# A change to a kernel

A Trainium2 kernel in raw Bass. Each change is traced through the code before it is run; then its result is given, and at the end why.

## The inputs

The reference program's inputs, by name, type and shape:

~~~text
x: float32 [50000, 128]
src: int32 [25000]
dst: int32 [25000]
edge_attr_64: float32 [25000, 64]
L0_gnn_W: float32 [256, 128]
L0_gnn_b: float32 [128]
L1_gnn_W_node: float32 [128, 128]
L1_gnn_b_node: float32 [128]
L1_gnn_W_edge: float32 [64, 128]
L1_gnn_b_edge: float32 [128]
L1_gnn_W_att: float32 [384, 1]
L1_gnn_b_att: float32 [1]
L1_gnn_W_m1: float32 [320, 128]
L1_gnn_b_m1: float32 [128]
L1_gnn_W_m2: float32 [128, 128]
L1_gnn_b_m2: float32 [128]
L1_gnn_W_m3: float32 [128, 128]
L1_gnn_b_m3: float32 [128]
~~~

## The kernel

This version passes the check below. Parts that the changes do not touch are left out, as marked.

~~~python
from contextlib import ExitStack
import concourse.bass as bass
from concourse import mybir
F32 = mybir.dt.float32
I32 = mybir.dt.int32
U8 = mybir.dt.uint8
ALU = mybir.AluOpType
ACT = mybir.ActivationFunctionType
AX_X = mybir.AxisListType.X
P = 128
TPG = 4
GE = TPG * P
SLOTS = 4
# ... lines 14 to 17 left out
class Steps:
    def __init__(self, eng, sem):
        self.eng, self.sem, self.base, self.n = eng, sem, 0, 0
    def inc(self, ins):
        ins.then_inc(self.sem, 1)
        self.n += 1
    def wait(self, later=0):
        self.eng.wait_ge(self.sem, self.base + (self.n - later))
    def enter(self, i, per_body):
        self.before, self.per_body = self.base + self.n, per_body
        self.base, self.n = self.before + i * per_body, 0
    def leave(self, trips):
        assert self.n == self.per_body, (self.n, self.per_body)
        self.base, self.n = self.before + trips * self.per_body, 0
def ago(g, d):
    k, u = g
    back = -((u - d) // SLOTS)
    return k - back, u - d + SLOTS * back
def over(eng, signal, g, each=1):
    k, u = g
    if isinstance(k, int) and k < 0:
        return
    if isinstance(signal, list):
        eng.wait_ge(signal[u], each * (k + 1))
    else:
        eng.wait_ge(signal, k * SLOTS + (u + 1))
def in_steps(eng, groups, deep, step, steps=None, per_loop=0, ahead=0, before_drain=None):
    first = deep + SLOTS
    first += (groups - ahead - first) % SLOTS
    trips = (groups - ahead - first) // SLOTS
    def peeled(m):
        step((m // SLOTS, m % SLOTS), lambda d: 0 <= m - d < groups)
    for m in range(first):
        peeled(m)
    with eng.Fori(0, trips) as i:
        if steps:
            steps.enter(i, per_loop)
        for m in range(first, first + SLOTS):
            step((i + m // SLOTS, m % SLOTS), lambda d: True)
    if steps:
        steps.leave(trips)
    for m in range(groups - ahead, groups + deep):
        if m == groups - ahead and before_drain:
            before_drain()
        peeled(m)
def pipeline(eng, groups, stages, steps=None, per_loop=0, ahead=0, before_drain=None):
    def step(g, live):
        for lag, stage in stages:
            if live(lag):
                stage(ago(g, lag))
    in_steps(eng, groups, max(lag for lag, _ in stages), step, steps, per_loop,
             max(ahead, -min(lag for lag, _ in stages)), before_drain)
def gnn_kernel(nc, x, src, dst, edge_attr, W0, b0, W_node, b_node, W_edge, b_edge, W_att, b_att,
               W_m1, b_m1, W_m2, b_m2, W_m3, b_m3, out):
    N, C = x.shape
    E, DE = edge_attr.shape
    TILES = -(-E // GE) * TPG
    G = TILES // TPG
    EP = TILES * P
    HALF = TILES // 2
    TAIL = E - (TILES - 1) * P
    LAST = G - 1
    assert C == P and 0 < TAIL <= P and TILES % 2 == 0 and HALF <= P
    def number(g):
        return g[0] * SLOTS + g[1]
    def mirrored(g):
        return (LAST - g[1]) + g[0] * -SLOTS
    with ExitStack() as ctx:
        def sb(name, shape, dt=F32):
            return ctx.enter_context(nc.sbuf_tensor(name, shape, dt))
        def sem(name):
            return ctx.enter_context(nc.semaphore(name))
        def ring(name):
            return [sem(f"{name}{u}") for u in range(SLOTS)]
# ... lines 92 to 97 stand in the diff
        logit_dst_dram = nc.dram_tensor("logit_dst_dram", [1, EP], F32).ap()
        logit_src_dram = nc.dram_tensor("logit_src_dram", [1, EP], F32).ap()
        part_dram = nc.dram_tensor("part_dram", [G, P, GE], F32).ap()
        ident = sb("ident", [P, P])
        flip = sb("flip", [HALF, HALF])
        ones = sb("ones", [P, P])
# ... lines 104 to 107 left out
        w1_edge = sb("w1_edge", [DE + 1, P])
# ... lines 109 to 121 left out
        u_edge = sb("u_edge", [P, DE + 1])
        dst_row = sb("dst_row", [HALF, 2, P], I32)
        next_row = sb("next_row", [HALF, 2, P], I32)
        src_row = sb("src_row", [HALF, 2, P], I32)
        same_row = sb("same_row", [HALF, 2, P])
        mirror_row = sb("mirror_row", [HALF, 2, P])
# ... lines 128 to 133 stand in the diff
        idx_now = sb("idx_now", [P, 2, SLOTS, 3 * TPG], I32)
        big = sb("big", [P, EP])
        xs = sb("xs", [P, SLOTS, GE])
        xd = sb("xd", [P, SLOTS, GE])
        flags = sb("flags", [P, SLOTS, GE], U8)
        xn = sb("xn", [P, 2, 2 * GE])
        hs = sb("hs", [P, 2, GE])
        hd = sb("hd", [P, 2, GE])
        m_a = sb("m_a", [P, 2, GE])
        run = sb("run", [P, 2, GE])
        y_out = sb("y_out", [P, SLOTS, GE])
        ea = sb("ea", [P, SLOTS, TPG * DE])
# ... lines 146 to 149 left out
        l_row = sb("l_row", [1, SLOTS, GE])
        logits = sb("logits", [HALF, 2, 2, P])
# ... lines 152 to 156 left out
        var = sb("var", [P, 2, 2 * TPG])
        newton = sb("newton", [P, 2, 2, 2 * TPG])
        rstd = sb("rstd", [P, SLOTS, 2 * TPG])
        bank = [ctx.enter_context(nc.psum_tensor(f"bank{i}", [P, 512], F32)) for i in range(8)]
        s_fill = sem("s_fill")
        s_index = sem("s_index")
        s_weights = sem("s_weights")
        s_zeroed = sem("s_zeroed")
        s_ident0 = sem("s_ident0")
        s_ident = sem("s_ident")
        s_ones = sem("s_ones")
# ... lines 168 to 174 stand in the diff
        s_idxT = sem("s_idxT")
        s_idx = sem("s_idx")
        s_flags_dram = sem("s_flags_dram")
        s_wdiff = sem("s_wdiff")
        s_wT = sem("s_wT")
        s_wT_in = sem("s_wT_in")
        s_u = sem("s_u")
# ... lines 182 to 189 stand in the diff
        a_product = sem("a_product")
        a_edge = sem("a_edge")
        a_copied = sem("a_copied")
        a_normed = sem("a_normed")
# ... lines 194 to 197 left out
        a_max = sem("a_max")
        a_back = sem("a_back")
        a_y = sem("a_y")
        s_spilled = sem("s_spilled")
        s_staged = sem("s_staged")
        s_scattered = ring("s_scattered")
        s_flags = ring("s_flags")
        s_ea = ring("s_ea")
        s_ea_tail = sem("s_ea_tail")
        s_normed = sem("s_normed")
        s_turned = sem("s_turned")
        s_eaT = sem("s_eaT")
        s_hd = sem("s_hd")
        s_first = sem("s_first")
        s_part = sem("s_part")
        s_part_out = ring("s_part_out")
        s_run0 = sem("s_run0")
        b_gathered = ring("b_gathered")
        b_part = ring("b_part")
# ... lines 217 to 219 left out
        b_lout = ring("b_lout")
        b_first = sem("b_first")
        b_sum = sem("b_sum")
        b_logits = sem("b_logits")
# ... lines 224 to 228 left out
        s_logits0 = sem("s_logits0")
        s_logits_in = sem("s_logits_in")
# ... lines 231 to 245 left out
        c_flags = ring("c_flags")
        c_y = ring("c_y")
        c_alpha = sem("c_alpha")
        c_wm = sem("c_wm")
        c_sum = sem("c_sum")
        c_back = sem("c_back")
        c_out = sem("c_out")
        c_scattered = ring("c_scattered")
        def flat(a):
            return a.rearrange("(o n) -> o n", o=1)
        def column(a):
# ... lines 257 to 268 stand in the diff
        A_GATHERS = 2 * TPG * 16
        GATHERS = TPG * 16
# ... lines 271 to 367 stand in the diff
            pool.memset(src_row[:, :, :], 0).then_inc(s_fill, 1)
            pool.memset(ident[:, :], 0.0)
            pool.memset(flip[:, :], 0.0).then_inc(s_ident0, 1)
            pool.wait_ge(s_ident0, 1)
            pool.affine_select(out=ident[:, :], in_=ident[:, :], compare_op=ALU.not_equal, fill=1.0, base=0,
                               pattern=[[-1, P]], channel_multiplier=1)
            pool.affine_select(out=flip[:, :], in_=flip[:, :], compare_op=ALU.not_equal, fill=1.0,
                               base=-(HALF - 1), pattern=[[1, HALF]], channel_multiplier=1).then_inc(s_ident, 1)
# ... lines 376 to 388 stand in the diff
                c = table * TPG + j
                return bass.IndirectOffsetOnAxis(ap=idx_now[:, table // 2, u, c:c + 1], axis=0)
            def gather(u, buf, table, rows, done):
                for j in range(TPG):
                    pool.indirect_dma_start(tile(buf, u, j), None, rows, at(u, table, j),
                                            bounds_check=last_row, oob_is_err=False).then_inc(done[u], 16)
            def scatter(u, done):
# ... lines 396 to 432 stand in the diff
            st = Steps(dve, s_dve)
            dve.memset(zero_u8[:, :], 0)
            dve.memset(one_last[:, :], 0.0)
            dve.memset(eaT[DE:DE + 1, :, :], 1.0).then_inc(s_eaT_ones, 1)
            dve.memset(ones[:, :], 1.0).then_inc(s_ones, 1)
# ... lines 438 to 443 stand in the diff
            st.wait()
            dve.scalar_tensor_tensor(out=idx_row[:, 2, :, :], in0=same_row[:, :, :], scalar=float(SKIP),
                                     in1=dst_row[:, :, :], op0=ALU.mult, op1=ALU.add).then_inc(s_idx_rows, 1)
            dve.tensor_copy(same_u8[:, :, :], same_row[:, :, :]).then_inc(s_same, 1)
            for h in range(2):
                ins = dve.tensor_copy(mirror_row[:, h, :], same_row[:, h, ::-1])
            ins.then_inc(s_mirrored, 1)
            dve.memset(idx[:, G, :], 0)
            dve.wait_ge(s_idxT, 1)
            for table in range(3):
                dve.tensor_copy(idx[:, 0:G, table * TPG:(table + 1) * TPG],
                                bank[table][:, 0:TILES].rearrange("p (g j) -> p g j", j=TPG))
            dve.tensor_scalar(is_last[:, :, :], bank[2][:, 0:TILES].rearrange("p (g j) -> p g j", j=TPG),
                              float(SKIP), None, ALU.is_lt).then_inc(s_idx, 1)
            for h in range(2):
                ins = dve.tensor_copy(mirror_u8[:, 1 - h, :], bank[3][0:HALF, h * P:(h + 1) * P])
            ins.then_inc(s_mirror, 1)
            dve.wait_ge(s_weights, 16 * N_W)
            dve.wait_ge(s_eaT_ones, 1)
            dve.memset(one_last[:, DE:DE + 1], 1.0)
            dve.tensor_tensor(w0_dst[:, :], w0_dst[:, :], w0_src[:, :], ALU.subtract).then_inc(s_wdiff, 1)
            dve.wait_ge(s_wT, 1)
            dve.tensor_copy(wnT[:, :], bank[4][:, 0:P])
            dve.tensor_copy(weT[:, 0:DE], bank[5][:, 0:DE]).then_inc(s_wT_in, 1)
# ... lines 468 to 470 left out
            dve.tensor_copy(u_edge[:, :], bank[7][:, 0:DE + 1]).then_inc(s_u_in, 1)
            LN_LINKS = 10
# ... lines 473 to 476 left out
            def norm_links(slots, m, mask_of=None):
                n0, q = st.n, len(slots)
                st.wait()
                dve.sem_inc(s_link, 1)
# ... lines 481 to 487 left out
                st.wait()
                st.inc(dve.tensor_scalar(v, mv[:, u0:u0 + q, 0:m, 1], EPS, None, ALU.add))
                yield
                st.wait()
                st.inc(dve.tensor_scalar(y.bitcast(I32), v.bitcast(I32), -0.5, float(RSQRT_SEED), ALU.mult, ALU.add))
                yield
                st.wait()
# ... lines 495 to 497 left out
                st.wait()
                st.inc(dve.tensor_tensor(t, t, v, ALU.mult))
                yield
                st.wait()
                st.inc(dve.scalar_tensor_tensor(out=t, in0=t, scalar=-10.0 / 3, in1=t, op0=ALU.add, op1=ALU.mult))
                yield
                st.wait()
                st.inc(dve.scalar_tensor_tensor(out=y, in0=t, scalar=5.0, in1=w, op0=ALU.add, op1=ALU.mult))
                yield
                st.wait()
                st.inc(dve.scalar_tensor_tensor(out=t, in0=y, scalar=-0.5, in1=y, op0=ALU.mult, op1=ALU.mult))
                yield
                st.wait()
# ... lines 511 to 515 left out
                st.wait()
# ... lines 517 to 519 left out
            LN_STEPS = SLOTS + SLOTS // 2 * LN_LINKS
# ... lines 521 to 527 left out
            def applies(g, tiles_of, turned, normed):
                u, tiles = g[1], tiles_of(g)
# ... lines 530 to 536 left out
            def step(g, live, norm, tiles_of, turned, normed, others):
                chain = norm()
                next(chain, None)
                if live(2):
                    if not (g[1] % 2 and live(1)):
                        st.wait(1 if live(0) else 0)
# ... lines 543 to 552 left out
            def max_a(g):
                u, d = g[1], g[1] % 2
                over(dve, a_biased, g)
                over(dve, a_flags, g, 16)
                over(dve, a_back, ago(g, 2))
                over(dve, a_max, ago(g, 1))
                dve.tensor_tensor_scan(run[:, d, :], flags[:, u, :], m_a[:, d, :], run[:, 1 - d, GE - 1:GE],
                                       ALU.mult, ALU.max).then_inc(a_max, 1)
            def add_y(g):
                over(dve, a_back, g)
                over(dve, a_copied, g)
                dve.tensor_tensor(segment(number(g)), bank[6 + g[1] % 2][:, :], segment(number(g)), ALU.add
# ... lines 565 to 571 stand in the diff
                                  u_edge[:, 0:DE].rearrange("p (j d) -> p j d", j=1).broadcast_to([P, TPG, DE]),
                                  ALU.mult).then_inc(a_product, 1)
            def edge_logits(g):
                over(dve, a_product, g)
                dve.tensor_reduce(logits_edge[:, bass.ds(number(g) * TPG, TPG)], product[:, :, :], AX_X, ALU.add
                                  ).then_inc(a_edge, 1)
# ... lines 578 to 587 stand in the diff
                u, d = g[1], g[1] % 2
                over(dve, s_turned, g)
                over(dve, s_flags, g, 16)
                over(dve, s_first, ago(g, 2))
                over(dve, s_hd, ago(g, 1))
                dve.tensor_tensor_scan(hd[:, d, ::-1], flags[:, u, :], bank[d][:, ::-1],
                                       hd[:, 1 - d, 0:1], ALU.mult, ALU.max).then_inc(s_hd, 1)
            def last_of(g):
                return is_last[:, bass.ds(mirrored(g), 1), :].rearrange("p g j -> p (g j)")
            def step_s(g, live):
                step(g, live, lambda: norms(g, live, tiles_s, TPG, last_of), tiles_s, s_turned, s_normed,
# ... lines 599 to 604 left out
            def tiles_b(g):
                return [tile(xs, g[1], j) for j in range(TPG)]
            def sum_b(g):
                u, d = g[1], g[1] % 2
                over(dve, b_first, g)
                over(dve, b_part, g, 16)
                over(dve, b_g1, ago(g, 2))
                dve.tensor_tensor(hd[:, d, :], bank[2 + d][:, :], xd[:, u, :], ALU.add).then_inc(b_sum, 1)
            def step_b(g, live):
                if live(2):
                    st.wait()
                    for _ in applies(ago(g, 2), tiles_b, b_turned, b_normed):
# ... lines 617 to 622 stand in the diff
                    sum_b(ago(g, 4))
                for _ in chain:
                    pass
            def add_edge():
                dve.wait_ge(s_logits_in, 16 * 3)
                dve.wait_ge(s_edge_const, 1)
                dve.tensor_tensor(logits[:, 0, :, :], logits[:, 0, :, :], edge_rows[:, :, :], ALU.add
                                  ).then_inc(s_logits, 1)
            all_over(dve, s_first)
# ... lines 632 to 638 stand in the diff
                              ).then_inc(s_ladd, 1)
            dve.wait_ge(s_ladd, 1)
            dve.tensor_reduce(sm[0:HALF, 0:1], logits[:, 0, :, :].rearrange("t h p -> t (h p)"), AX_X, ALU.max
                              ).then_inc(s_max, 1)
            dve.wait_ge(s_maxT, 1)
            dve.tensor_reduce(mrow[:, 0:1], bank[0][0:1, 0:HALF], AX_X, ALU.max).then_inc(s_max1, 1)
            dve.wait_ge(s_maxb, 1)
            dve.tensor_scalar(sm[:, 1:2], bank[1][:, 0:1], -1.0, None, ALU.mult).then_inc(s_negmax, 1)
# ... lines 647 to 649 left out
            dve.tensor_copy(weights[:, :], bank[3][:, 0:TILES]).then_inc(s_exps_in, 1)
            all_over(dve, b_third)
            dve.memset(run[:, 1, GE - 1:GE], 0.0).then_inc(s_run0, 1)
            dve.wait_ge(s_run0, 3)
            def weigh(g):
# ... lines 655 to 657 left out
                dve.tensor_tensor(hd[:, d, :], segment(number(g)), bank[d][:, :], ALU.mult).then_inc(c_wm, 1)
            def sum_c(g):
                u, d = g[1], g[1] % 2
                over(dve, c_wm, g)
                over(dve, c_flags, g, 16)
                over(dve, c_back, ago(g, 2))
                over(dve, c_sum, ago(g, 1))
                dve.tensor_tensor_scan(run[:, d, :], flags[:, u, :], hd[:, d, :], run[:, 1 - d, GE - 1:GE],
                                       ALU.mult, ALU.add).then_inc(c_sum, 1)
            def add_out(g):
                u, d = g[1], g[1] % 2
# ... lines 669 to 676 stand in the diff
            def turn(dest, source, rows=P):
# ... lines 678 to 683 stand in the diff
                for h in range(2):
                    ins = pe.transpose(bank[table][:, h * HALF:(h + 1) * HALF], idx_row[:, table, h, :],
                                       ident[0:HALF, 0:HALF])
            pe.wait_ge(s_mirrored, 1)
            for h in range(2):
                ins = pe.matmul(bank[3][0:HALF, h * P:(h + 1) * P], flip[:, :], mirror_row[:, h, :],
# ... lines 690 to 692 left out
            pe.transpose(bank[4][:, 0:P], wn[:, :], ident[:, :])
            pe.transpose(bank[5][:, 0:DE], we[:, :], ident[0:DE, 0:DE]).then_inc(s_wT, 1)
# ... lines 695 to 704 left out
            def turn_a(g):
# ... lines 706 to 709 left out
                turn(bank[2 + d], lambda j: tile(xn, d, TPG + j)).then_inc(a_turned, 1)
# ... lines 711 to 723 left out
            def turn_s(g):
# ... lines 725 to 730 left out
                turn(bank[2 + d], lambda j: tile(ea, u, j, DE), DE).then_inc(s_turned, 1)
# ... lines 732 to 741 left out
            pe.wait_ge(s_ea_tail, 32)
# ... lines 743 to 773 left out
            def step_b(g, live):
# ... lines 775 to 777 left out
                if live(5) and not live(4):
                    pe.wait_ge(s_max, 1)
                    all_over(pe, b_hs)
                    pe.transpose(bank[0][0:1, 0:HALF], sm[0:HALF, 0:1], ident[0:HALF, 0:HALF]).then_inc(s_maxT, 1)
# ... lines 782 to 788 left out
            pe.matmul(bank[2][:, 0:1], ones[0:HALF, :], sm[0:HALF, 2:3], start=True, stop=True).then_inc(s_sum, 1)
# ... lines 790 to 805 left out
        def _(act):
            act.wait_ge(s_index, 16 * 9)
            for dest, a in ((w0_dst[:, :], W0[0:C, :]), (w0_src[:, :], W0[C:2 * C, :]),
# ... lines 809 to 814 left out
                act.dma_start(dest, a).then_inc(s_weights, 16)
            act.wait_ge(s_zeroed, 1)
            act.dma_start(bnode_last[:, DE:DE + 1], column(b_node)).then_inc(s_weights, 16)
            act.dma_start(weT[:, DE:DE + 1], column(b_edge)).then_inc(s_weights, 16)
            def copy_a(g):
                over(act, a_gathered, g, A_GATHERS)
                act.activation(segment(number(g)), xd[:, g[1], :], ACT.Copy).then_inc(a_copied, 1)
# ... lines 822 to 827 left out
            def bias_a(g):
                d = g[1] % 2
                over(act, a_msg, g)
                over(act, a_max, ago(g, 2))
                act.activation(m_a[:, d, :], bank[4 + d][:, :], ACT.Identity, bias=col[:, 0:1]
# ... lines 833 to 841 stand in the diff
                    stage_s((0, u))
            pipeline(act, G, [(0, copy_a), (1, relu_a), (2, bias_a)], ahead=4, before_drain=first_stages)
            def edge_s(g):
                d = g[1] % 2
                over(act, s_turned, g)
                over(act, s_first, ago(g, 2))
                act.activation(eaT[0:DE, d, :], bank[2 + d][0:DE, :], ACT.Copy).then_inc(s_eaT, 1)
            def part_s(g):
                u, d = g[1], g[1] % 2
                over(act, s_first, g)
# ... lines 852 to 858 stand in the diff
                over(act, b_first, ago(g, 2))
                act.activation(hs[:, d, :], bank[d][:, :], ACT.Relu).then_inc(b_hs, 1)
            def logits_b(g):
                u, d = g[1], g[1] % 2
                over(act, b_first, g)
                over(act, b_lout, ago(g, SLOTS), 16)
                act.activation(l_row[:, u, :], bank[4 + d][0:1, :], ACT.Copy).then_inc(b_logits, 1)
            def gelu1_b(g):
                d = g[1] % 2
                over(act, b_sum, g)
# ... lines 869 to 876 left out
            def exponentials():
                act.wait_ge(s_negmax, 1)
                act.activation(logits[:, 1, :, :].rearrange("t h p -> t (h p)"),
# ... lines 880 to 886 stand in the diff
                               ).then_inc(b_msg, 1)
            all_over(act, s_staged)
            all_over(act, s_normed)
            all_over(act, s_part_out, 32)
            act.wait_ge(s_spilled, 16 * G)
            pipeline(act, G, [(1, relu_b), (3, logits_b), (4, gelu1_b), (5, gelu2_b), (6, message_b)])
            def wide_c(g):
                d = g[1] % 2
                over(act, c_alpha, ago(g, 2))
                act.activation(m_a[:, d, :].rearrange("p (j c) -> p j c", c=P),
                               weights[:, bass.ds(number(g) * TPG, TPG)].rearrange("p (j c) -> p j c", c=1)
                               .broadcast_to([P, TPG, P]), ACT.Identity, scale=sm[:, 3:4]).then_inc(c_wide, 1)
# ... lines 899 to 921 left out
~~~

## The check

Each version is built for the chip and then run in the instruction-level simulator with its race detector on. The run must end, and the outputs must be finite and agree with the reference within bounds. A version can fail by a data race, a semaphore race, a deadlock, NaN or inf, wrong values, a read of memory that it has not written, or a refusal by the build. The simulator fills memory that was never written with NaN and refuses most reads of bytes that still belong to an earlier tile.

## Change 1, to the kernel above

~~~diff
--- before.py
+++ after.py
@@ -92,6 +92,9 @@
         def all_over(eng, signal, each=1):
             for n in range(G - SLOTS, G) if isinstance(signal, list) else (LAST,):
                 over(eng, signal, (n // SLOTS, n % SLOTS), each)
+        src_sorted = nc.dram_tensor("src_sorted", [EP, 1], I32).ap()
+        dst_sorted = nc.dram_tensor("dst_sorted", [EP, 1], I32).ap()
+        edge_attr_sorted = nc.dram_tensor("edge_attr_sorted", [EP, DE], F32).ap()
         same_dram = nc.dram_tensor("same_dram", [1, EP + 1], U8).ap()
         mirror_dram = nc.dram_tensor("mirror_dram", [1, EP], U8).ap()
         y_dram = nc.dram_tensor("y_dram", [G, P, GE], F32).ap()
@@ -128,6 +131,17 @@
         same_u8 = sb("same_u8", [HALF, 2, P], U8)
         mirror_u8 = sb("mirror_u8", [HALF, 2, P], U8)
         zero_u8 = sb("zero_u8", [1, 1], U8)
+        descents = sb("descents", [HALF, 1])
+        unsorted = sb("unsorted", [1, 1], I32)
+        lower = sb("lower", [P, P])
+        square = sb("square", [P, P])
+        below = sb("below", [P, EP // 4], U8)
+        own = sb("own", [P, 1])
+        counts = sb("counts", [P, 6])
+        ranks = sb("ranks", [P, TILES], I32)
+        rank_now = sb("rank_now", [P, 1], I32)
+        src_now = sb("src_now", [P, 1], I32)
+        dst_now = sb("dst_now", [P, 1], I32)
         idx_row = sb("idx_row", [HALF, 3, 2, P])
         idx = sb("idx", [P, G + 1, 3 * TPG], I32)
         is_last = sb("is_last", [P, G, TPG])
@@ -168,7 +182,10 @@
         s_dve = sem("s_dve")
         s_link = sem("s_link")
         s_same = sem("s_same")
+        a_rows = sem("a_rows")
         s_rows = sem("s_rows")
+        b_rows = sem("b_rows")
+        c_rows = sem("c_rows")
         s_mirrored = sem("s_mirrored")
         s_mirror = sem("s_mirror")
         s_idx_rows = sem("s_idx_rows")
@@ -182,8 +199,19 @@
         s_u_in = sem("s_u_in")
         s_eaT_ones = sem("s_eaT_ones")
         s_copy = sem("s_copy")
-        s_taken = sem("s_taken")
         s_issue = sem("s_issue")
+        s_descents = sem("s_descents")
+        s_descents_sum = sem("s_descents_sum")
+        s_unsorted = sem("s_unsorted")
+        u_dst_in = sem("u_dst_in")
+        u_step = sem("u_step")
+        u_lower0 = sem("u_lower0")
+        u_lower = sem("u_lower")
+        u_ranked = sem("u_ranked")
+        u_in = sem("u_in")
+        u_taken = sem("u_taken")
+        u_out = sem("u_out")
+        u_index = sem("u_index")
         a_flags = ring("a_flags")
         a_gathered = ring("a_gathered")
         a_ea = ring("a_ea")
@@ -257,12 +285,21 @@
             return a.rearrange("(n o) -> n o", o=1)
         def tile(buf, u, j, width=P):
             return buf[:, u, j * width:(j + 1) * width]
+        def last(g):
+            return isinstance(g[0], int) and number(g) == LAST
         def segment(n):
             return big[:, bass.ds(n * GE, GE)]
+        def take(copy, buf, g, taken):
+            copy(idx_now[:, buf, g[1]:g[1] + 2, :], idx[:, bass.ds(number(g), 2), :]).then_inc(taken, 1)
+        def pair_over(eng, taken, g):
+            k, u = g
+            eng.wait_ge(taken, k * (SLOTS // 2) + (u // 2 + 1))
         def whole(dram, n):
             return dram[bass.ds(n, 1), :, :].rearrange("g p n -> p (g n)")
         block = ctx.enter_context(nc.Block())
         N_W = 19
+        DST_PIECE = E // 5
+        assert E % DST_PIECE == 0
         COPIES = G - SLOTS
         PIECE = P * (N // (COPIES * P))
         assert (N - COPIES * PIECE) % 8 == 0
@@ -271,97 +308,109 @@
         @block.sync
         def _(sp):
             sp.wait_ge(s_fill, 3)
-            for row, a, shift in ((dst_row, dst, 0), (next_row, dst, 1), (src_row, src, 0)):
-                mid, end = HALF * P, (TILES - 1) * P
-                sp.dma_start(row[:, 0, :], a[shift:mid + shift].rearrange("(t p) -> t p", p=P)
-                             ).then_inc(s_index, 16)
-                sp.dma_start(row[0:HALF - 1, 1, :], a[mid + shift:end + shift].rearrange("(t p) -> t p", p=P)
-                             ).then_inc(s_index, 16)
-                sp.dma_start(row[HALF - 1:HALF, 1, 0:TAIL - shift], flat(a[end + shift:E])).then_inc(s_index, 16)
-            sp.wait_ge(s_same, 1)
-            sp.dma_start(same_dram[:, 0:1], zero_u8[:, :]).then_inc(s_flags_dram, 16)
-            for h in range(2):
-                sp.dma_start(same_dram[0, 1 + h * HALF * P:1 + (h + 1) * HALF * P].rearrange("(t p) -> t p", p=P),
-                             same_u8[:, h, :]).then_inc(s_flags_dram, 16)
-            sp.wait_ge(s_mirror, 1)
-            for h in range(2):
-                sp.dma_start(mirror_dram[0, h * HALF * P:(h + 1) * HALF * P].rearrange("(t p) -> t p", p=P),
-                             mirror_u8[:, h, :]).then_inc(s_flags_dram, 16)
-            sp.wait_ge(s_flags_dram, 16 * 5)
-            def copy_x(first, rows, b):
-                sp.dma_start(out[bass.ds(first, rows), :].rearrange("(a b) c -> a (b c)", b=b),
-                             x[bass.ds(first, rows), :].rearrange("(a b) c -> a (b c)", b=b)).then_inc(s_copy, 16)
-            def edges_in(g, n, done):
-                ends = isinstance(n, int) and n == LAST
-                tiles = TPG - 1 if ends else TPG
-                sp.dma_start(ea[:, g[1], 0:tiles * DE].rearrange("p (j d) -> p j d", d=DE),
-                             edge_attr[bass.ds(n * GE, tiles * P), :].rearrange("(j p) d -> p j d", p=P)
-                             ).then_inc(done[g[1]], 16)
-                if ends:
-                    sp.dma_start(ea[0:TAIL, g[1], tiles * DE:TPG * DE], edge_attr[E - TAIL:E, :]
-                                 ).then_inc(s_ea_tail, 16)
-            def edges_a(g):
-                over(sp, a_product, ago(g, SLOTS))
-                edges_in(g, number(g), a_ea)
-            def flags_a(g):
-                over(sp, a_max, ago(g, SLOTS))
-                sp.dma_start(flags[:, g[1], :], same_dram[:, bass.ds(number(g) * GE, GE)].broadcast_to([P, GE])
-                             ).then_inc(a_flags[g[1]], 16)
-            def spill(g):
-                over(sp, a_y, g)
-                sp.dma_start(whole(y_dram, number(g)), segment(number(g))).then_inc(s_spilled, 16)
-            def copy_piece(g):
-                copy_x((number(g) - SLOTS) * PIECE, PIECE, PIECE // P)
-            def copy_rest():
-                copy_x(COPIES * PIECE, N - COPIES * PIECE, 8)
-            pipeline(sp, G, [(0, flags_a), (0, edges_a), (-SLOTS, copy_piece), (7, spill)], before_drain=copy_rest)
-            def inputs_s(g):
-                over(sp, s_hd, ago(g, SLOTS))
-                sp.dma_start(flags[:, g[1], :], mirror_dram[:, bass.ds(number(g) * GE, GE)].broadcast_to([P, GE])
-                             ).then_inc(s_flags[g[1]], 16)
-                over(sp, s_turned, ago(g, SLOTS))
-                edges_in(g, mirrored(g), s_ea)
-            def part_out(g):
-                k, u = g
-                over(sp, s_part, g)
-                sp.dma_start(whole(part_dram, mirrored(g)), xd[:, u, :]).then_inc(s_part_out[u], 16)
-                sp.dma_start(logit_dst_dram[:, bass.ds(mirrored(g) * GE, GE)], l_row[:, u, :]
-                             ).then_inc(s_part_out[u], 16)
-            all_over(sp, a_max)
-            all_over(sp, a_product)
-            pipeline(sp, G, [(0, inputs_s), (6, part_out)])
-            all_over(sp, s_part_out, 32)
-            sp.wait_ge(s_logits0, 1)
-            def logits_in(q, dram, done):
-                mid, end = HALF * P, (TILES - 1) * P
-                sp.dma_start(logits[:, q, 0, :], dram[0, 0:mid].rearrange("(t p) -> t p", p=P)).then_inc(done, 16)
-                sp.dma_start(logits[0:HALF - 1, q, 1, :], dram[0, mid:end].rearrange("(t p) -> t p", p=P)
-                             ).then_inc(done, 16)
-                sp.dma_start(logits[HALF - 1:HALF, q, 1, 0:TAIL], dram[:, end:E]).then_inc(done, 16)
-            logits_in(0, logit_dst_dram, s_logits_in)
-            def part_in(g):
-                over(sp, b_sum, ago(g, SLOTS))
-                sp.dma_start(xd[:, g[1], :], whole(part_dram, number(g))).then_inc(b_part[g[1]], 16)
-            def logits_out(g):
-                over(sp, b_logits, g)
-                sp.dma_start(logit_src_dram[:, bass.ds(number(g) * GE, GE)], l_row[:, g[1], :]
-                             ).then_inc(b_lout[g[1]], 16)
-            pipeline(sp, G, [(0, part_in), (6, logits_out)])
-            all_over(sp, b_lout, 16)
-            logits_in(1, logit_src_dram, s_logits_in)
-            sp.wait_ge(s_spilled, 16 * G)
-            all_over(sp, b_sum)
-            def flags_c(g):
-                over(sp, c_sum, ago(g, SLOTS))
-                sp.dma_start(flags[:, g[1], :], same_dram[:, bass.ds(number(g) * GE, GE)].broadcast_to([P, GE])
-                             ).then_inc(c_flags[g[1]], 16)
-            def rows_y_c(g):
-                over(sp, c_out, ago(g, SLOTS))
-                sp.dma_start(xd[:, g[1], :], whole(y_dram, number(g))).then_inc(c_y[g[1]], 16)
-            pipeline(sp, G, [(0, flags_c), (0, rows_y_c)])
+            def rows_in(src, dst, done):
+                for row, a, shift in ((dst_row, dst, 0), (next_row, dst, 1), (src_row, src, 0)):
+                    mid, end = HALF * P, (TILES - 1) * P
+                    sp.dma_start(row[:, 0, :], a[shift:mid + shift].rearrange("(t p) -> t p", p=P)
+                                 ).then_inc(done, 16)
+                    sp.dma_start(row[0:HALF - 1, 1, :], a[mid + shift:end + shift].rearrange("(t p) -> t p", p=P)
+                                 ).then_inc(done, 16)
+                    sp.dma_start(row[HALF - 1:HALF, 1, 0:TAIL - shift], flat(a[end + shift:E])).then_inc(done, 16)
+            rows_in(src, dst, s_index)
+            def phases(edge_features):
+                sp.wait_ge(s_same, 1)
+                sp.dma_start(same_dram[:, 0:1], zero_u8[:, :]).then_inc(s_flags_dram, 16)
+                for h in range(2):
+                    sp.dma_start(same_dram[0, 1 + h * HALF * P:1 + (h + 1) * HALF * P].rearrange("(t p) -> t p", p=P),
+                                 same_u8[:, h, :]).then_inc(s_flags_dram, 16)
+                sp.wait_ge(s_mirror, 1)
+                for h in range(2):
+                    sp.dma_start(mirror_dram[0, h * HALF * P:(h + 1) * HALF * P].rearrange("(t p) -> t p", p=P),
+                                 mirror_u8[:, h, :]).then_inc(s_flags_dram, 16)
+                sp.wait_ge(s_flags_dram, 16 * 5)
+                def copy_x(first, rows, b):
+                    sp.dma_start(out[bass.ds(first, rows), :].rearrange("(a b) c -> a (b c)", b=b),
+                                 x[bass.ds(first, rows), :].rearrange("(a b) c -> a (b c)", b=b)).then_inc(s_copy, 16)
+                def edges_in(g, n, done):
+                    ends = isinstance(n, int) and n == LAST
+                    tiles = TPG - 1 if ends else TPG
+                    sp.dma_start(ea[:, g[1], 0:tiles * DE].rearrange("p (j d) -> p j d", d=DE),
+                                 edge_features[bass.ds(n * GE, tiles * P), :].rearrange("(j p) d -> p j d", p=P)
+                                 ).then_inc(done[g[1]], 16)
+                    if ends:
+                        sp.dma_start(ea[0:TAIL, g[1], tiles * DE:TPG * DE], edge_features[E - TAIL:E, :]
+                                     ).then_inc(s_ea_tail, 16)
+                def edges_a(g):
+                    over(sp, a_product, ago(g, SLOTS))
+                    edges_in(g, number(g), a_ea)
+                def flags_a(g):
+                    over(sp, a_max, ago(g, SLOTS))
+                    sp.dma_start(flags[:, g[1], :], same_dram[:, bass.ds(number(g) * GE, GE)].broadcast_to([P, GE])
+                                 ).then_inc(a_flags[g[1]], 16)
+                def spill(g):
+                    over(sp, a_y, g)
+                    sp.dma_start(whole(y_dram, number(g)), segment(number(g))).then_inc(s_spilled, 16)
+                def copy_piece(g):
+                    copy_x(g[0] * (SLOTS * PIECE) + (g[1] - SLOTS) * PIECE, PIECE, PIECE // P)
+                def copy_rest():
+                    copy_x(COPIES * PIECE, N - COPIES * PIECE, 8)
+                pipeline(sp, G, [(0, flags_a), (0, edges_a), (-SLOTS, copy_piece), (7, spill)], before_drain=copy_rest)
+                def inputs_s(g):
+                    over(sp, s_hd, ago(g, SLOTS))
+                    sp.dma_start(flags[:, g[1], :], mirror_dram[:, bass.ds(number(g) * GE, GE)].broadcast_to([P, GE])
+                                 ).then_inc(s_flags[g[1]], 16)
+                    over(sp, s_turned, ago(g, SLOTS))
+                    edges_in(g, mirrored(g), s_ea)
+                def part_out(g):
+                    k, u = g
+                    over(sp, s_part, g)
+                    sp.dma_start(whole(part_dram, mirrored(g)), xd[:, u, :]).then_inc(s_part_out[u], 16)
+                    sp.dma_start(logit_dst_dram[:, bass.ds(mirrored(g) * GE, GE)], l_row[:, u, :]
+                                 ).then_inc(s_part_out[u], 16)
+                all_over(sp, a_max)
+                all_over(sp, a_product)
+                pipeline(sp, G, [(0, inputs_s), (6, part_out)])
+                all_over(sp, s_part_out, 32)
+                sp.wait_ge(s_logits0, 1)
+                def logits_in(q, dram, done):
+                    mid, end = HALF * P, (TILES - 1) * P
+                    sp.dma_start(logits[:, q, 0, :], dram[0, 0:mid].rearrange("(t p) -> t p", p=P)).then_inc(done, 16)
+                    sp.dma_start(logits[0:HALF - 1, q, 1, :], dram[0, mid:end].rearrange("(t p) -> t p", p=P)
+                                 ).then_inc(done, 16)
+                    sp.dma_start(logits[HALF - 1:HALF, q, 1, 0:TAIL], dram[:, end:E]).then_inc(done, 16)
+                logits_in(0, logit_dst_dram, s_logits_in)
+                def part_in(g):
+                    over(sp, b_sum, ago(g, SLOTS))
+                    sp.dma_start(xd[:, g[1], :], whole(part_dram, number(g))).then_inc(b_part[g[1]], 16)
+                def logits_out(g):
+                    over(sp, b_logits, g)
+                    sp.dma_start(logit_src_dram[:, bass.ds(number(g) * GE, GE)], l_row[:, g[1], :]
+                                 ).then_inc(b_lout[g[1]], 16)
+                pipeline(sp, G, [(0, part_in), (6, logits_out)])
+                all_over(sp, b_lout, 16)
+                logits_in(1, logit_src_dram, s_logits_in)
+                sp.wait_ge(s_spilled, 16 * G)
+                all_over(sp, b_sum)
+                def flags_c(g):
+                    over(sp, c_sum, ago(g, SLOTS))
+                    sp.dma_start(flags[:, g[1], :], same_dram[:, bass.ds(number(g) * GE, GE)].broadcast_to([P, GE])
+                                 ).then_inc(c_flags[g[1]], 16)
+                def rows_y_c(g):
+                    over(sp, c_out, ago(g, SLOTS))
+                    sp.dma_start(xd[:, g[1], :], whole(y_dram, number(g))).then_inc(c_y[g[1]], 16)
+                pipeline(sp, G, [(0, flags_c), (0, rows_y_c)])
+            sp.wait_ge(s_unsorted, 1)
+            with sp.If(sp.value_load(unsorted[0:1, 0:1], min_val=0, max_val=EP) > 0):
+                for c in range(0, E, DST_PIECE):
+                    sp.dma_start(big[:, c:c + DST_PIECE].bitcast(I32),
+                                 flat(dst[c:c + DST_PIECE]).broadcast_to([P, DST_PIECE])).then_inc(u_dst_in, 16)
+                sp.wait_ge(u_out, 48 * TILES)
+                rows_in(src_sorted.rearrange("n o -> (n o)"), dst_sorted.rearrange("n o -> (n o)"), u_index)
+                phases(edge_attr_sorted)
+            with sp.Else():
+                phases(edge_attr)
         @block.gpsimd
         def _(pool):
-            taken = Steps(pool, s_taken)
             last_row = pool.to_reg(N - 1)
             pool.memset(dst_row[:, :, :], N).then_inc(s_fill, 1)
             pool.memset(next_row[:, :, :], N).then_inc(s_fill, 1)
@@ -376,13 +425,6 @@
             pool.memset(weT[:, :], 0.0)
             pool.memset(bnode_last[:, :], 0.0).then_inc(s_zeroed, 1)
             pool.memset(logits[:, :, :, :], LOWEST / 4).then_inc(s_logits0, 1)
-            def take(buf, done, each):
-                def stage(g):
-                    if g[1] % 2 == 0:
-                        over(pool, done, ago(g, SLOTS), each)
-                        over(pool, done, ago(g, SLOTS - 1), each)
-                        taken.inc(pool.tensor_copy(idx_now[:, buf, g[1]:g[1] + 2, :], idx[:, bass.ds(number(g), 2), :]))
-                return stage
             def issue(g):
                 pool.sem_inc(s_issue, 1)
             def at(u, table, j):
@@ -396,37 +438,62 @@
                 for j in range(TPG):
                     pool.indirect_dma_start(out, at(u, 2, j), tile(y_out, u, j), None,
                                             bounds_check=last_row, oob_is_err=False).then_inc(done[u], 16)
+            last_edge = pool.to_reg(EP - 1)
+            pool.wait_ge(s_unsorted, 1)
+            with pool.If(pool.value_load(unsorted[0:1, 0:1], min_val=0, max_val=EP) > 0):
+                pool.memset(lower[:, :], 1.0).then_inc(u_lower0, 1)
+                pool.wait_ge(u_lower0, 1)
+                pool.affine_select(out=lower[:, :], in_=lower[:, :], compare_op=ALU.is_gt, fill=0.0, base=0,
+                                   pattern=[[-1, P]], channel_multiplier=1).then_inc(u_lower, 1)
+                pool.wait_ge(u_ranked, 1)
+                def place(t, rows):
+                    pool.dma_start(ea[0:rows, 0, 0:DE], edge_attr[bass.ds(t * P, rows), :]).then_inc(u_in, 16)
+                    pool.dma_start(src_now[0:rows, :], column(src[bass.ds(t * P, rows)])).then_inc(u_in, 16)
+                    pool.dma_start(dst_now[0:rows, :], column(dst[bass.ds(t * P, rows)])).then_inc(u_in, 16)
+                    pool.tensor_copy(rank_now[:, :], ranks[:, bass.ds(t, 1)]).then_inc(u_taken, 1)
+                    pool.wait_ge(u_taken, t + 1)
+                    pool.wait_ge(u_in, t * 48 + 48)
+                    pool.sem_inc(s_issue, 1)
+                    for buf, dram in ((ea[:, 0, 0:DE], edge_attr_sorted), (src_now[:, :], src_sorted),
+                                      (dst_now[:, :], dst_sorted)):
+                        pool.indirect_dma_start(dram, bass.IndirectOffsetOnAxis(ap=rank_now[:, 0:1], axis=0), buf,
+                                                None, bounds_check=last_edge, oob_is_err=False
+                                                ).then_inc(u_out, 16)
+                    pool.wait_ge(u_out, t * 48 + 48)
+                    pool.sem_inc(s_issue, 1)
+                with pool.Fori(0, TILES - 1) as t:
+                    place(t, P)
+                place(TILES - 1, TAIL)
             pool.wait_ge(s_idx, 1)
             def gather_a(g):
                 over(pool, a_normed, ago(g, SLOTS))
                 over(pool, a_copied, ago(g, SLOTS))
-                taken.wait()
+                pair_over(pool, a_rows, g)
                 issue(g)
                 gather(g[1], xs, 0, x, a_gathered)
                 gather(g[1], xd, 1, x, a_gathered)
-            pipeline(pool, G, [(0, take(0, a_gathered, A_GATHERS)), (0, gather_a)], taken, SLOTS // 2)
+            pipeline(pool, G, [(0, gather_a)])
             pool.wait_ge(s_copy, 16 * (COPIES + 1))
             def scatter_s(g):
                 over(pool, s_staged, g)
-                taken.wait()
+                pair_over(pool, s_rows, g)
                 issue(g)
                 scatter(g[1], s_scattered)
-            pipeline(pool, G, [(0, take(1, s_scattered, GATHERS)), (0, scatter_s)], taken, SLOTS // 2)
+            pipeline(pool, G, [(0, scatter_s)])
             all_over(pool, s_scattered, GATHERS)
-            all_over(pool, a_gathered, A_GATHERS)
             all_over(pool, a_normed)
             def gather_b(g):
                 over(pool, b_normed, ago(g, SLOTS))
-                taken.wait()
+                pair_over(pool, b_rows, g)
                 issue(g)
                 gather(g[1], xs, 0, out, b_gathered)
-            pipeline(pool, G, [(0, take(0, b_gathered, GATHERS)), (0, gather_b)], taken, SLOTS // 2)
+            pipeline(pool, G, [(0, gather_b)])
             def scatter_c(g):
                 over(pool, c_out, g)
-                taken.wait()
+                pair_over(pool, c_rows, g)
                 issue(g)
                 scatter(g[1], c_scattered)
-            pipeline(pool, G, [(0, take(1, c_scattered, GATHERS)), (0, scatter_c)], taken, SLOTS // 2)
+            pipeline(pool, G, [(0, scatter_c)])
             all_over(pool, c_scattered, GATHERS)
         @block.vector
         def _(dve):
@@ -438,6 +505,47 @@
             dve.memset(run[:, 1, GE - 1:GE], 0.0)
             dve.memset(hd[:, 1, 0:1], 0.0).then_inc(s_run0, 1)
             dve.wait_ge(s_index, 16 * 9)
+            st.inc(dve.tensor_tensor(mirror_row[:, :, :], dst_row[:, :, :], next_row[:, :, :], ALU.is_gt))
+            st.wait()
+            dve.tensor_reduce(descents[:, :], mirror_row[:, :, :].rearrange("t h p -> t (h p)"), AX_X, ALU.add
+                              ).then_inc(s_descents, 1)
+            dve.wait_ge(s_descents_sum, 1)
+            dve.tensor_copy(unsorted[:, :], bank[6][0:1, 0:1]).then_inc(s_unsorted, 1)
+            dve.wait_ge(s_unsorted, 1)
+            with dve.If(dve.value_load(unsorted[0:1, 0:1], min_val=0, max_val=EP) > 0):
+                ut = Steps(dve, u_step)
+                dve.wait_ge(u_dst_in, 16 * (E // DST_PIECE))
+                dve.memset(big[:, E:EP], float(N))
+                ut.inc(dve.tensor_copy(big[:, 0:E], big[:, 0:E].bitcast(I32)))
+                dve.wait_ge(s_ident, 1)
+                dve.wait_ge(u_lower, 1)
+                QUARTER = EP // 4
+                with dve.Fori(0, TILES) as t:
+                    ut.enter(t, 10)
+                    here = big[:, bass.ds(t * P, P)]
+                    ut.wait()
+                    ut.inc(dve.tensor_tensor(square[:, :], here, ident[:, :], ALU.mult))
+                    ut.wait()
+                    ut.inc(dve.tensor_reduce(own[:, :], square[:, :], AX_X, ALU.add))
+                    ut.wait()
+                    for q in range(4):
+                        ut.inc(dve.tensor_scalar(below[:, :], big[:, q * QUARTER:(q + 1) * QUARTER], own[:, 0:1],
+                                                 0.0, ALU.is_lt, ALU.add, accum_out=counts[:, q:q + 1]))
+                        ut.wait()
+                    ut.inc(dve.scalar_tensor_tensor(out=square[:, :], in0=here, scalar=own[:, 0:1],
+                                                    in1=lower[:, :], op0=ALU.is_equal, op1=ALU.mult))
+                    ut.wait()
+                    ut.inc(dve.tensor_reduce(counts[:, 4:5], square[:, :], AX_X, ALU.add))
+                    ut.wait()
+                    ut.inc(dve.tensor_reduce(counts[:, 5:6], counts[:, 0:5], AX_X, ALU.add))
+                    ut.wait()
+                    dve.tensor_copy(ranks[:, bass.ds(t, 1)], counts[:, 5:6])
+                    ut.inc(dve.tensor_scalar(here, here, -0.5, None, ALU.add))
+                ut.leave(TILES)
+                ut.wait()
+                dve.sem_inc(u_ranked, 1)
+                dve.wait_ge(u_index, 16 * 9)
+                dve.sem_inc(s_link, 1)
             st.inc(dve.tensor_tensor(same_row[:, :, :], dst_row[:, :, :], next_row[:, :, :], ALU.is_equal))
             dve.tensor_copy(idx_row[:, 0, :, :], src_row[:, :, :])
             dve.tensor_scalar(idx_row[:, 1, :, :], dst_row[:, :, :], float(N - 1), None, ALU.min)
@@ -565,7 +673,7 @@
                                   ).then_inc(a_y, 1)
             def edge_product(g):
                 over(dve, a_ea, g, 16)
-                if isinstance(g[0], int) and number(g) == LAST:
+                if last(g):
                     dve.wait_ge(s_ea_tail, 16)
                 over(dve, a_edge, ago(g, 1))
                 dve.tensor_tensor(product[:, :, :], ea[:, g[1], :].rearrange("p (j d) -> p j d", d=DE),
@@ -578,10 +686,16 @@
             def step_a(g, live):
                 if live(0):
                     over(dve, a_gathered, g, A_GATHERS)
+                if g[1] % 2 and live(-3):
+                    take(dve.tensor_copy, 0, ago(g, -3), a_rows)
                 step(g, live, lambda: norms(g, live, tiles_a, 2 * TPG), tiles_a, a_turned, a_normed,
                      [(4, edge_product), (4, max_a), (4, edge_logits), (5, add_y)])
             dve.wait_ge(s_run0, 1)
-            in_steps(dve, G, 5, step_a, st, LN_STEPS)
+            for u in range(0, SLOTS, 2):
+                take(dve.tensor_copy, 0, (0, u), a_rows)
+            in_steps(dve, G, 5, step_a, st, LN_STEPS, ahead=3)
+            for u in range(0, SLOTS, 2):
+                take(dve.tensor_copy, 0, (0, u), b_rows)
             def tiles_s(g):
                 return [big[:, bass.ds(mirrored(g) * GE + j * P, P)] for j in range(TPG)]
             def spread_s(g):
@@ -617,6 +731,8 @@
                         pass
                 if live(0):
                     over(dve, b_gathered, g, GATHERS)
+                if g[1] % 2 and live(-3):
+                    take(dve.tensor_copy, 0, ago(g, -3), b_rows)
                 chain = norms(g, live, tiles_b, TPG)
                 next(chain, None)
                 if live(4):
@@ -632,7 +748,7 @@
             dve.wait_ge(s_edgeT, 1)
             dve.tensor_scalar(edge_rows[:, :, :].rearrange("t h p -> t (h p)"), bank[7][0:HALF, 0:2 * P],
                               u_edge[0:HALF, DE:DE + 1], None, ALU.add).then_inc(s_edge_const, 1)
-            in_steps(dve, G, 4, step_b, st, LN_STEPS, before_drain=add_edge)
+            in_steps(dve, G, 4, step_b, st, LN_STEPS, ahead=3, before_drain=add_edge)
             dve.wait_ge(s_logits_in, 16 * 6)
             dve.wait_ge(s_logits, 1)
             dve.tensor_tensor(logits[:, 0, :, :], logits[:, 0, :, :], logits[:, 1, :, :], ALU.add
@@ -669,8 +785,16 @@
                 over(dve, c_back, g)
                 over(dve, c_y, g, 16)
                 over(dve, c_scattered, ago(g, SLOTS), GATHERS)
+                if not (isinstance(g[0], int) and g[0] == 0):
+                    if u % 2:
+                        take(dve.tensor_copy, 1, ago(g, 1), c_rows)
+                    elif last(g):
+                        take(dve.tensor_copy, 1, g, c_rows)
                 dve.tensor_tensor(y_out[:, u, :], bank[6 + d][:, :], xd[:, u, :], ALU.add).then_inc(c_out, 1)
             all_over(dve, b_msg)
+            all_over(dve, s_scattered, GATHERS)
+            for v in range(0, SLOTS, 2):
+                take(dve.tensor_copy, 1, (0, v), c_rows)
             pipeline(dve, G, [(1, weigh), (2, sum_c), (4, add_out)])
         @block.tensor
         def _(pe):
@@ -678,6 +802,10 @@
                 for j in range(TPG):
                     ins = pe.transpose(dest[0:rows, j * P:(j + 1) * P], source(j), ident[:, :])
                 return ins
+            pe.wait_ge(s_ones, 1)
+            pe.wait_ge(s_descents, 1)
+            pe.matmul(bank[6][0:1, 0:1], descents[:, :], ones[0:HALF, 0:1], start=True, stop=True
+                      ).then_inc(s_descents_sum, 1)
             pe.wait_ge(s_ident, 1)
             pe.wait_ge(s_idx_rows, 1)
             for table in range(3):
@@ -833,9 +961,15 @@
                                ).then_inc(a_biased, 1)
             act.wait_ge(s_weights, 16 * N_W)
             act.wait_ge(s_run0, 1)
+            def copy_rows(dest, rows):
+                return act.activation(dest, rows, ACT.Copy)
             def stage_s(g):
                 over(act, a_y, g)
                 over(act, s_scattered, ago(g, SLOTS), GATHERS)
+                if g[1] % 2:
+                    take(lambda o,i: act.activation(o.bitcast(F32),i.bitcast(F32),ACT.Copy), 1, ago(g, 1), s_rows)
+                elif last(g):
+                    take(copy_rows, 1, g, s_rows)
                 act.activation(y_out[:, g[1], :], segment(number(g)), ACT.Copy).then_inc(s_staged, 1)
             def first_stages():
                 for u in range(SLOTS):
@@ -852,7 +986,7 @@
                 over(act, s_part_out, ago(g, SLOTS), 32)
                 act.activation(xd[:, u, :], bank[4 + d][:, :], ACT.Copy)
                 act.activation(l_row[:, u, :], bank[6 + d][0:1, :], ACT.Copy).then_inc(s_part, 1)
-            pipeline(act, G, [(-SLOTS, stage_s), (2, edge_s), (4, part_s)])
+            pipeline(act, G, [(-SLOTS, stage_s), (2, edge_s), (4, part_s)], ahead=SLOTS + 1)
             def relu_b(g):
                 d = g[1] % 2
                 over(act, b_turned, g)
@@ -880,7 +1014,7 @@
                                logits[:, 0, :, :].rearrange("t h p -> t (h p)"), ACT.Exp,
                                bias=sm[0:HALF, 1:2], accum_out=sm[0:HALF, 2:3]).then_inc(s_exps, 1)
             def message_b(g):
-                if isinstance(g[0], int) and number(g) == LAST:
+                if last(g):
                     exponentials()
                 over(act, b_third, g)
                 act.activation(segment(number(g)), bank[7][:, :], ACT.Identity, bias=col[:, 2:3]
~~~

### Trace

1. The diff in order:
- DRAM: `src_sorted`, `dst_sorted`, `edge_attr_sorted`.
- SBUF: `descents`, `unsorted`, `lower`, `square`, `below`, `own`, `counts`, `ranks`, `rank_now`, `src_now`, `dst_now`.
- Semaphores: `s_taken` goes; `a_rows`, `s_rows`, `b_rows`, `c_rows`, the `s_descents` group and the `u_` group come.
- Helpers: `last`, `take`, `pair_over`, `DST_PIECE`.
- sync: the body becomes `phases`, called in both branches of an `If`; `copy_piece` is rewritten.
- gpsimd: sort placement under `If`; the `take` stages are removed.
- vector: descent test, ranking under `If`, takes for `a_rows`, `b_rows`, `c_rows`; `ahead=3`.
- tensor: a matmul into `bank[6]`.
- scalar: takes for `s_rows`, one through a bitcast to F32; `ahead=SLOTS + 1`.

2. Space. `below` takes EP/4 bytes per partition and the rest about 1 KiB plus `ranks`. The total cannot be formed, since many allocations are left out. The growth is small beside `big`, which takes 4*EP bytes.

3. Descent test. DVE writes `mirror_row` after `s_index` reaches 144, then `st.wait()`, then reduces into `descents`. PE waits `s_ones` and `s_descents` before the matmul with K=HALF, M=1, N=1. DVE waits `s_descents_sum`, copies `bank[6][0:1, 0:1]` to int32, and increments `s_unsorted`. Can PE reuse bank 6 too soon? PE next waits `s_idx_rows`, which DVE increments after that copy. `mirror_row` is rewritten later by DVE behind `s_unsorted` and `st.wait()`. Each engine that branches waits `s_unsorted` before `value_load`. Closed.

4. Ranking counts. `ut.enter(t, 10)`: product, own reduce, four quarter counts, the equality product, its reduce, the total and the `-0.5` update make 2+4+1+1+1+1 = 10. `leave` agrees. The copy into `ranks` has no increment, but the following DVE instruction has one, and the Trainium skill gives VectorE's queue as strict FIFO.

5. Ranking arithmetic. `lower` keeps 1 where p-j > 0. `own[p]` is the diagonal of `here`. Earlier tiles hold their value minus 0.5, so equal earlier keys count as lower, while later equal keys do not. Tile 0 counts all smaller keys plus earlier equal keys in the tile; a middle tile adds earlier tiles' equal keys. Padding has value N and so ranks at E or above. The ranks form a stable permutation of 0 to EP-1. The int-to-float conversion of `big` is exactly in place, each element over itself. Closed.

6. Placement. For t=0, three DMAs raise `u_in` to 48; `rank_now` is copied and `u_taken` is 1; three scatters raise `u_out` to 48 before t=1 reloads the buffers. A middle t waits 48t+48 on both. Each wait requires the full sum of everything issued, so partial completions cannot satisfy it early. The last tile loads TAIL rows but scatters 128. Are the other rows unwritten? They hold the previous tile's data and go to ranks at or above E, which `rows_in` and `edges_in` never read, stopping at E. SP waits `u_out` at 48*TILES before reading the sorted tensors or writing `ea`. Closed.

7. `dst_row`, `next_row` and `src_row` are reloaded on `u_index`. DVE's earlier reads precede `s_unsorted`; DVE waits `u_index` 144 before `same_row`. The `u_ranked` increment follows `ut.wait()`, and `big` is refilled by ACT only after `a_gathered`, whose gathers pool issues after `u_ranked`. Ordered.

8. `a_rows`. DVE takes pairs 0 and 2 first: value 2. At m=1, `ago((0,1),-3)` is (1,0): slots 0,1 are rewritten after gathers 0 and 1 were waited at m=0 and m=1. At m=3 it is (1,2). Gather 4 waits 1*2+1 = 3, which m=1 supplies. With `ahead=3` the loop stops where m+3 is still below G; in the drain `live(-3)` is tested. An odd G leaves a last pair reading row G, which exists and is zeroed. Does DVE's own read of `idx` follow its write? Between them lies the `s_wT_in` to PE exchange and `s_u_in`; some wait lines there are left out. The visible `s_wT` wait alone does not prove it, but the later chains come after those FIFO writes. This point rests partly on unseen lines.

9. `b_rows`. The first takes run after `step_a` has waited on every `a_gathered`, so pool's removed `all_over` is covered. Later takes follow the same numbers. `gather_b` reads `out` after the retained `all_over(pool, s_scattered, GATHERS)`.

10. `c_rows`. DVE waits all `s_scattered`, then takes pairs 0 and 2. At `add_out((1,1))` it has waited `c_scattered` for groups 0 and 1, and takes (1,0). Scatter 4 waits 3. Could it deadlock, since scatter 4 needs `add_out` of 5? That one waits scatter 1, `c_y` for 5 and `c_back` for 5; SP's row 5 needs `c_out` of 1. None needs scatter 4. An even LAST takes its own pair. Closed.

11. `s_rows`. `first_stages` stages 0 to 3 and takes at u=1 and u=3. Scatter 0 waits 1. Stage 5 has waited scatter 1, stage 4 scatter 0, then the pair (1,0) is taken. With `ahead=5` the loop's largest staged group is G-2, so LAST is an integer in the drain and `last(g)` works. ACT reads `idx` after `a_gathered`, which follows pool's `s_idx` wait. Only ACT increments `s_rows`. Closed.

12. The bitcast: `act.activation(o.bitcast(F32),i.bitcast(F32),ACT.Copy)`. Row numbers become subnormal fp32 patterns. Do they survive? Both views are 4-byte, so shape and alignment hold. All indices are non-negative, and with SKIP added stay far from the NaN pattern if SKIP keeps the fp32 arithmetic exact; SKIP's line is left out. The Trainium skill's ScalarE table page gives x' = fma(x, scale, bias) in fp32, and reports hardware equal to its steps bitwise over a corpus including subnormals for the functions tested. An identity cubic then returns the same bits, with no flush stated. The other call, `copy_rows`, converts int32 through fp32, exact below 2^24. If a flush occurred, every staged scatter would target row 0 and values would be wrong; nothing printed supports that.

13. SP. `copy_piece` is algebraically the same: (4k+u-4)*PIECE. Only one branch of `phases` executes, so counts such as `s_flags_dram` at 80 and `s_spilled` at 16*G hold.

14. Weighing. No certain fault was found. The riskiest access is the F32 copy of integer row numbers on ScalarE; it closes on an fp32 fma with scale 1 and bias 0 leaving subnormals unchanged. Second is the ordering of DVE's `idx` read, with part of it in lines left out. Forecast: a pass, with wrong values as the main alternative.

Verdict before the run: it passes the check (chance of passing: 64 in 100).

### Result

The version failed with a data race.

~~~text
RaceCondition: Single-core race (core 0)
WRITE(idx_now) without proper synchronization with prior op READ(idx_now) that updates s_scattered1 to 720, but this WRITE only waited on s_scattered1 >= 704.
Prior Instruction I-1883 :  PL DMACopy out=[dt.float32@out_0_dram_set:[[128, 50000], [1, 128]]] in=[dt.float32@y_out_set+512:[[2048, 128], [1, 128]], dt.int32@idx_now_set+68:[[96, 128], [1, 1]], R[Pool_val_49999_1609]] queue=qPoolDynamic mode=Copy oob_is_err=False cce_op=AluOpType.bypass single_packet=False ant_dge_precooked=False  update:S[s_scattered1]+=16
Current Instruction I-6335 : ACT Activation wait:S[s_scattered0]>=768 out=[dt.int32@idx_now_set+48:[[96, 128], [1, 24]]] in=[dt.int32@idx_set+576:[[600, 128], [1, 24]], 0, 1, 0] func=ActivationFunctionType.Copy  update:S[s_rows]++1
Prior Instruction Traceback:
  File 
~~~

## Trying a fix

The current instruction is ACT's copy into `idx_now` at +48, buffer 1 slot 0, 24 elements: slots 0 and 1. Its source, `idx` at +576, is row 48; rows of 600 elements make G 49, so this is `take(copy_rows, 1, g, s_rows)` for LAST = 48. The prior read, +68, is slot 1: group 45's first scatter, raising `s_scattered1` from 704 to 720. `stage_s` waited only `s_scattered0` >= 768, group 44. A pair taken at an odd group has both slots waited; the lone last group does not, yet `take` always writes two. The repair must leave slot 1 alone or wait for group 45. Slot 1 would receive only unused row 49, so copying one row needs no further wait. `add_out` repeats the slip with `c_scattered`. The traceback is cut.

~~~diff
--- before.py
+++ after.py
@@ -290,6 +290,6 @@
         def segment(n):
             return big[:, bass.ds(n * GE, GE)]
-        def take(copy, buf, g, taken):
-            copy(idx_now[:, buf, g[1]:g[1] + 2, :], idx[:, bass.ds(number(g), 2), :]).then_inc(taken, 1)
+        def take(copy, buf, g, taken, rows=2):
+            copy(idx_now[:, buf, g[1]:g[1] + rows, :], idx[:, bass.ds(number(g), rows), :]).then_inc(taken, 1)
         def pair_over(eng, taken, g):
             k, u = g
@@ -790,5 +790,5 @@
                         take(dve.tensor_copy, 1, ago(g, 1), c_rows)
                     elif last(g):
-                        take(dve.tensor_copy, 1, g, c_rows)
+                        take(dve.tensor_copy, 1, g, c_rows, 1)
                 dve.tensor_tensor(y_out[:, u, :], bank[6 + d][:, :], xd[:, u, :], ALU.add).then_inc(c_out, 1)
             all_over(dve, b_msg)
@@ -970,5 +970,5 @@
                     take(lambda o,i: act.activation(o.bitcast(F32),i.bitcast(F32),ACT.Copy), 1, ago(g, 1), s_rows)
                 elif last(g):
-                    take(copy_rows, 1, g, s_rows)
+                    take(copy_rows, 1, g, s_rows, 1)
                 act.activation(y_out[:, g[1], :], segment(number(g)), ACT.Copy).then_inc(s_staged, 1)
             def first_stages():
~~~

The last takes of `s_rows` and `c_rows` now write slot 0 alone, whose group 44 scatters the stage has already waited for. Each still increments once, so group 48 finds its 25, and no wait is added that could deadlock. The pairs of `a_rows` and `b_rows` keep both rows behind two gather waits. What remains is a fault the race hid: the F32 bitcast copy of row numbers could give wrong values if subnormals were flushed. A pass is likelier. Chance of passing: 72 in 100.

The patched version passed the check.

The run confirms that writing slot 0 alone closes the reported race, and it also passes with the F32 bitcast still in place, so the fault that the try said remained, wrong values through that copy, did not show in the simulator. The patch cures the fault, adds no wait and gives up no part of the change. The `c_rows` edit was not tested alone, and the patched version was not run on a chip.

## Why change 1 failed

The deciding rule, from the message, is that a compute engine's write must be ordered after each earlier DMA read of the bytes it covers; the wait for group 44's scatters in slot 0 says nothing of group 45's in slot 1. Before the change the removed stage waited for both slots, through `ago(g, SLOTS)` and `ago(g, SLOTS - 1)`, ahead of each paired copy.

A chip could be harmed. The Trainium skill's architecture overview calls unsynchronised concurrent access to the same memory a real hazard. The extra row is zeroed by `dve.memset(idx[:, G, :], 0)`, so an overtaken scatter would write to row 0 of `out` (not run).

The trace in hindsight. Step 11 went wrong. It ran the odd case, "Stage 5 has waited scatter 1, stage 4 scatter 0", then accepted LAST because "`last(g)` works". It took the wait for one slot to cover the copy of two. Setting `g[1]:g[1] + 2` against the single `ago(g, SLOTS)` for an even LAST would have shown the gap; that branch runs only for an odd G.

Step 10 is false in the same way at "An even LAST takes its own pair. Closed." No run reported that race; it is read from the code. Step 8 noticed that an odd G leaves a pair reading row G, but that thought was not carried to the buffer's second slot.

Step 12's "every staged scatter" is too wide, since group 48's rows go through `copy_rows`. The access that step 14 called the riskiest was not the fault: the patched version keeps the bitcast and passes, so the row numbers survive it in the simulator. Step 8's doubt about DVE's `idx` read rested partly on lines not printed, and the passing run reports no race there. Step 1 lists `s_rows` among the semaphores that come, but the diff prints `s_rows = sem("s_rows")` as an unchanged line.

To carry over. When one copy refills two ring slots, check the last unpaired group separately: the copy must be ordered, directly or through a chain of waits, after the last reader of every slot it writes.
